# A change to a kernel

A Trainium2 kernel in raw Bass. Each change is traced through the code before it is run; then its result is given, and at the end why.

## The inputs

The reference program's inputs, by name, type and shape:

~~~text
L0_attn_x: float32 [32, 512, 256]
L0_attn_Wq: float32 [256, 256]
L0_attn_bq: float32 [256]
L0_attn_Wk: float32 [256, 256]
L0_attn_bk: float32 [256]
L0_attn_Wv: float32 [256, 256]
L0_attn_bv: float32 [256]
L0_attn_Wp: float32 [256, 256]
L0_attn_bp: float32 [256]
L0_attn_Wo: float32 [256, 256]
L0_attn_bo: float32 [256]
L0_attn_u: float32 [1, 16, 1, 16]
L0_attn_v: float32 [1, 16, 1, 16]
L0_ffn_gate_w: float32 [256, 8]
L0_ffn_w1: float32 [8, 256, 1024]
L0_ffn_w2: float32 [8, 1024, 256]
~~~

## The kernel

This version passes the check below. Parts that the changes do not touch are left out, as marked.

~~~python
from contextlib import ExitStack
import numpy as np
import concourse.bass as bass
from concourse import mybir
ALU = mybir.AluOpType
ACT = mybir.ActivationFunctionType
F32 = mybir.dt.float32
F32R = mybir.dt.float32r
BF16 = mybir.dt.bfloat16
U32 = mybir.dt.uint32
AX_X = mybir.AxisListType.X
P = 128
D = 256
DC = D // P
B = 32
S = 512
TT = S // P
H = 16
HD = D // H
NQ = 4
QH = H // NQ
GH = 2
ROWS = P // GH
COPIES = ROWS // HD
MH = P // HD
NE = 8
F = 1024
FC = F // P
CAP = 2 * S // NE
HALF = B // 2
GB = 4
# ... lines 32 to 35 left out
def wait(eng, sem, value):
    if isinstance(value, int) and value <= 0:
        return
    eng.wait_ge(sem, value)
def wait_alone(eng, sem, value):
    wait(eng, sem, value)
    if not isinstance(value, int):
        eng.nop(nofuse=True)
class Shared:
    def __init__(self, nc, ctx):
        def sb(name, words, dt=F32):
            return ctx.enter_context(nc.sbuf_tensor(name, [P, words], dt))
        self.ident = sb("ident", P)
# ... lines 49 to 76 left out
def shape_constants():
# ... lines 78 to 82 left out
    ident = np.eye(P, dtype=np.float32)
    first_row = (np.arange(2)[None, :] * HALF + np.arange(P)[:, None] // NE).astype(np.float32) * np.float32(S)
    picks_high = ((1, 1, 0, 0), (1, 0, 1, 0))
    spread = np.zeros((P, 2, 2, P), np.float32)
    for head in range(MH):
        for kind in range(2):
            for copy in range(COPIES):
                row = head % GH * ROWS + copy * HD
                spread[head * HD:(head + 1) * HD, kind, 1 - picks_high[kind][copy], row:row + HD] = np.eye(HD)
    return sinusoid, ident, first_row, spread
def attention_phase(nc, x, gate_w, w, w1, w2, consts, xn_d, xt_d, xs_d, att_d, sums_d, shared):
    sin_d, ident_d, first_row_d, spread_d = consts
    NS = 4
    PACK = P // 4
# ... lines 97 to 99 left out
    LAG = 2
    NX = 8
    NW = 4
    BH = 2 * H
    QUADS = 2 * NQ
    GROUPS = BH // GH
    NG8 = H // GH
    TILES = BH // MH
    QUERIES, KEYS = 0, 1
    ITERS = B // 2
    with ExitStack() as ctx:
        m = Memory(nc, ctx, "att")
        ident, picks, chosen = shared.ident, shared.picks, shared.chosen
        w1s, w2s = shared.weights()
        xg = shared.tokens()
        spread_at = (QH // GH * HD, QH // GH * HD + MH // GH * P + HD)
        spread_back = (QH // GH * HD, HD)
        spread = m.sb("spread", [P, spread_at[1] + MH // GH * P], F32R)
# ... lines 118 to 122 left out
        shifted = m.sb("shifted", [P, NX, TT, S])
        wst = shifted[:, 1].rearrange("p t s -> p (t s)").rearrange("p (k c n) -> p k c n", k=4, c=DC)
        sinus = shifted[:, 0].rearrange("p t s -> p (t s)")[:, 0:DC * S].rearrange("p (c s) -> p c s", c=DC)
        flat = shifted[:, :, :, :].rearrange("p k t s -> p (k t s)")
# ... lines 127 to 134 left out
        kc = m.sb("kc", [P, 2, S], F32R)
        qu = m.sb("qu", [P, 2, S], F32R)
        qv = m.sb("qv", [P, 2, S], F32R)
        kd = m.sb("kd", [P, 2, S], F32R)
        val = m.sb("val", [P, 2, TT, H, HD + 1])
        xo = shared.ring[:, :].rearrange("p (k t c) -> p k t c", k=NW, t=TT)
        mn = m.sb("mn", [P, NX, TT])
        pt = m.sb("pt", [P, TT, S])
        osb = m.sb("osb", [P, 2, QH, P])
        rows = shared.gathered[:, DC * S:(DC + 2) * S].rearrange("p (h s) -> p h s", h=2)
        best = m.sb("best", [P, 2, CAP])
        first_row = m.sb("first_row", [P, 2])
        scores_t = pt[:, 0:2]
        probs = pt[:, 2:4].rearrange("p h (t r) -> p h t r", t=TT)
        small = osb[:, :, :, :].rearrange("p k h t -> p (k h t)")
        top, den, inv = (small[:, k * P:(k + 1) * P] for k in range(3))
        gw = small[:, 3 * P:3 * P + DC * (2 * PACK - NE)].rearrange("p (c n) -> p c n", c=DC)
        stats = small[:, 4 * P:4 * P + NS * TT * 6].rearrange("p (n t k) -> p n t k", n=NS, t=TT)
        mv = small[:, 5 * P:5 * P + NS * TT * 2].rearrange("p (n t k) -> p n t k", n=NS, t=TT)
        sd = small[:, 6 * P:6 * P + NS * TT].rearrange("p (n t) -> p n t", n=NS)
        rstd = small[:, 6 * P + NS * TT:6 * P + 2 * NS * TT].rearrange("p (n t) -> p n t", n=NS)
        eps = small[:, 7 * P:7 * P + 1]
        where = chosen[:, :].bitcast(U32).rearrange("p (h r) -> p h r", h=2)
        token = picks[:, :].bitcast(F32).rearrange("p (h r) -> p h r", h=2)
# ... lines 159 to 164 stand in the diff
        qn_k = qn[:, 1]
        op = m.ps("op", [P, S])
        mp = m.ps("mp", [P, S])
        bias_k, bias_p = vectors[:, 1], vectors[:, 2]
        gate_in = m.sem("gate_in")
        padded = m.sem("padded")
        spread_zero = m.sem("spread_zero")
        eps_set = m.sem("eps_set")
        x_in = [m.sem(f"x_in{s}") for s in range(NS)]
        stat = m.sem("stat")
        aggr = m.sem("aggr")
        root = m.sem("root")
        recip = m.sem("recip")
        normed = m.sem("normed")
        turned = m.sem("turned")
        copied = m.sem("copied")
        scored = m.sem("scored")
        kept = m.sem("kept")
        xn_stored = [m.sem(f"xn_stored{s}") for s in range(NS)]
        xt_stored = [m.sem(f"xt_stored{s}") for s in range(NS)]
        by_token = m.sem("by_token")
        step = m.sem("step")
        exped = m.sem("exped")
        by_expert = m.sem("by_expert")
        row = m.sem("row")
# ... lines 190 to 228 left out
        x_written = [m.sem(f"x_written{k}") for k in range(NX)]
        x_shifted = [m.sem(f"x_shifted{k}") for k in range(NX)]
# ... lines 231 to 233 left out
        t_full = m.sem("t_full")
        t_out_dve = m.sem("t_out_dve")
        t_out_act = m.sem("t_out_act")
# ... lines 237 to 239 left out
        def even_group(kk, last):
            g = kk // GH + 1
            return g if kk % GH == 0 and not (last and g >= GROUPS) else None
        def odd_group(kk, last):
            g = (kk + 7) // GH
            return g if kk % GH == 1 and not (last and g >= GROUPS) else None
        def query_tile(kk, last):
            t = (kk + 3) // MH + 1
            return t if kk % MH == 5 and not (last and t >= TILES) else None
        def key_tile(kk, last):
            t = (kk - 3) // MH + 1
            return t if kk % MH == 3 and not (last and t >= TILES) else None
        def values_at(kk, last):
            half = {9: 0, H - 1: 1}.get(kk % H)
            return (kk // H + 1, half) if half is not None and not (last and kk // H + 1 >= 2) else None
# ... lines 255 to 259 left out
        def of_slot(kk):
            return kk % NX, kk // NX
        def of_head(kk):
            j = kk % GH
            return slice(j * ROWS, (j + 1) * ROWS)
        with nc.Block() as block:
            @block.sync
            def _(sp):
# ... lines 268 to 279 left out
                sp.dma_start(ident[:, :], ident_d).then_inc(gate_in, 16)
# ... lines 281 to 286 left out
                for kind in range(2):
                    for k in range(MH // GH):
                        rows = slice(k * GH * HD, (k + 1) * GH * HD)
                        at = spread_at[kind] + k * P
                        sp.dma_start(spread[rows, at:at + P].bitcast(F32), spread_d[rows, kind, 0]).then_inc(const_in, 16)
# ... lines 292 to 308 left out
                def write_x(i, kk):
                    slot, turn = of_slot(kk)
                    wait_alone(sp, x_shifted[slot], (i * (BH // NX) + turn) * 16)
                    for half in range(2):
                        rows = slice(2 * half, 2 * half + 2)
                        wait_alone(sp, x_out, (i * BH + kk) * 2 + half + 1)
                        sp.dma_start(xs_d[slot].rearrange("(p t c) -> p t c", t=TT, c=S + 1)[:, rows], xo[:, kk % NW, rows]).then_inc(x_written[slot], 16)
                def store_o(i, q):
                    wait_alone(sp, o_out, i * QUADS + q + 1)
                    at = bass.ds(i * 2 + q // NQ, 1)
                    dst = att_d[at].rearrange("o (q h v) t -> (o q) v h t", q=NQ, h=QH)
                    for t in range(TT):
                        sp.dma_start(dst[q % NQ, :, :, t * P:(t + 1) * P], osb[32 * t:32 * t + HD, q % 2]).then_inc(o_stored[q % 2], 16)
                    for t in range(TT):
                        row = 32 * t + HD
                        sp.dma_start(sums_d[at].rearrange("o (q h) t -> (o q) h t", q=NQ)[q % NQ:q % NQ + 1, :, t * P:(t + 1) * P],
# ... lines 325 to 330 left out
                def body(i):
                    first = isinstance(i, int) and i == 0
                    last = isinstance(i, int) and i == ITERS - 1
                    for kk in range(BH):
# ... lines 335 to 338 left out
                        if kk % QH == 0 and not (first and kk < 2 * QH):
                            store_o(i, kk // QH - 2)
                        if last and kk == BH - 2:
                            for k in range(NX):
                                sp.wait_ge(x_written[k], B * H // NX * 32)
                            load_first(sp, w1, 0, w1s).then_inc(shared.w1_in, 16)
                            load_second(sp, w2, 0, w2s).then_inc(shared.w2_in, 16)
                for i in range(ITERS):
                    body(i)
                store_o(ITERS - 1, QUADS - 2)
                store_o(ITERS - 1, QUADS - 1)
# ... lines 350 to 352 left out
            def _(pool):
                pool.memset(spread[:, :].bitcast(F32), 0.0).then_inc(spread_zero, 1)
                pool.memset(val[:, :, :, :, :], 0.0).then_inc(ones_set, 1)
                wait_alone(pool, ones_set, 1)
                pool.memset(val[:, :, :, :, HD:HD + 1], 1.0).then_inc(ones_set, 1)
# ... lines 358 to 362 left out
                def split_queries(v, k, spread_full, high, low):
                    wait_alone(pool, spread_full, v * (MH // GH))
                    pool.tensor_copy(by_tile(qc[:, k, 0]), in_order(qn[:, k])).then_inc(high, 1)
                    wait_alone(pool, high, v + 1)
                    pool.tensor_tensor(by_tile(qc[:, k, 1]), in_order(qn[:, k]), by_tile(qc[:, k, 0].bitcast(F32)),
                                       ALU.subtract).then_inc(low, 1)
# ... lines 369 to 376 left out
                def keys(i, t):
                    v = i * TILES + t
                    wait_alone(pool, k_kept, v + 1)
                    wait_alone(pool, kd_full, v * (MH // GH))
# ... lines 381 to 383 left out
                def split_xt(b, s):
                    wait_alone(pool, xt_in, (b + 1) * 16)
                    wait_alone(pool, q_full, (b - 1) * (H // MH))
                    wait_alone(pool, k_full, (b - 1) * (H // MH))
# ... lines 388 to 391 left out
                def read_x(i, kk):
                    slot, turn = of_slot(kk)
                    wait_alone(pool, x_written[slot], (i * (BH // NX) + turn + 1) * 32)
                    wait_alone(pool, t_full, (i * BH + kk - NX + 1) * TT)
                    pool.dma_start(shifted[:, slot], xs_d[slot][S:S + S * S].rearrange("(p t c) -> p t c", t=TT, c=S)).then_inc(x_shifted[slot], 16)
# ... lines 397 to 400 left out
                keys(0, 0)
# ... lines 402 to 412 left out
                def body(i):
                    last = isinstance(i, int) and i == ITERS - 1
                    for kk in range(BH):
                        t = kk // MH + 1
                        if not (last and kk + LEAD - 2 >= BH):
                            read_x(i, kk + LEAD - 2)
                        if kk % MH == 4 and not (last and t >= TILES):
                            keys(i, t)
                        if kk % MH == 5 and not (last and t >= TILES):
                            with_u(i, t)
                        if kk % MH == 6 and t % 2 and not last:
                            split_xt(i * 2 + 2 + t // 2, t // 2)
                        if kk % MH == MH - 1 and not (last and t + 1 >= TILES):
                            with_v(i, t + 1)
                for i in range(ITERS):
# ... lines 428 to 437 left out
            def _(act):
# ... lines 439 to 442 left out
                def copy_turned(b):
                    act.wait_ge(turned, b + 1)
                    wait(act, xt_stored[b % NS], b // NS * 16)
                    wait(act, scored, b - NS + 1)
                    act.activation(xts[:, b % NS].rearrange("p c (q t) -> p c q t", t=TT),
                                   quad[:, b % 2].rearrange("p c (t q) -> p c q t", t=TT), ACT.Copy).then_inc(copied, 1)
# ... lines 449 to 451 left out
                def keep_queries(i, t):
                    v = i * TILES + t
                    act.wait_ge(q_full, v + 1)
                    wait(act, qu_low, v)
                    wait(act, qv_low, v)
                    wait(act, k_low, v)
# ... lines 458 to 464 left out
                for b in range(B):
# ... lines 466 to 471 left out
                        keep_positions(b - 3)
                    if b == 5:
                        act.activation(wqkv[:, 0], wst[:, 0:3], ACT.Copy).then_inc(w_high, 1)
                    if 6 <= b < 6 + NG8 // 2:
                        g = 2 * (b - 6) + 1
                        act.wait_ge(p_spread, g + 1)
                        act.activation(pos[:, g], op[:, :], ACT.Copy).then_inc(p_out_act, 1)
                    if b == 22:
                        act.wait_ge(biased, 2)
                        keep_queries(0, 0)
                    if b == 25:
                        keep_keys(0, 0)
                copy_turned(B - 1)
                def x_evacuate(i, kk, half):
                    if half == 0 and not (isinstance(i, int) and i * BH + kk < NW):
                        slot, turn = of_slot(kk - NW)
                        act.wait_ge(x_written[slot], (i * (BH // NX) + turn + 1) * 32)
                    act.wait_ge(x_full, (i * BH + kk) * 2 + half + 1)
                    act.activation(xo[:, kk % NW, 2 * half:2 * half + 2, 1:S + 1], xp[:, :, :], ACT.Copy).then_inc(x_out, 1)
                def exponential(i, kk, t):
                    act.wait_ge(added, (i * BH + kk) * TT + t + 1)
                    act.activation(shifted[:, kk % NX, t], shifted[:, kk % NX, t], ACT.Exp, bias=mn[:, kk % NX, t:t + 1],
                                   scale=-1.0).then_inc(exp_done, 1)
                def t_evacuate(i, kk):
# ... lines 496 to 502 stand in the diff
                    wait(act, o_stored[q % 2], (u - q % 2) * (TT * 16))
                    act.activation(osb[:, q % 2].rearrange("p h t -> p (h t)"), op[:, :], ACT.Copy).then_inc(o_out, 1)
                act.wait_ge(edge_set, 1)
                for k in range(LEAD - 1):
                    x_evacuate(0, k, 0)
                    x_evacuate(0, k, 1)
                    if k == 0:
                        act.wait_ge(scored, B)
                        act.activation(scores_t, tp[:, :, :], ACT.Copy).then_inc(kept, 1)
                act.wait_ge(step, 2)
                act.activation(p3, p3, ACT.Exp).then_inc(exped, 1)
                x_evacuate(0, LEAD - 1, 0)
                x_evacuate(0, LEAD - 1, 1)
                keep_queries(0, 1)
                exponential(0, 0, 0)
                def body(i):
                    first = isinstance(i, int) and i == 0
                    last = isinstance(i, int) and i == ITERS - 1
                    for kk in range(BH):
                        positions = not (last and kk + LEAD >= BH)
                        queries = query_tile(kk - 1, last) if kk else None
                        keys = key_tile(kk - 1, last) if kk else None
                        if not (first and kk == 0):
                            exponential(i, kk - 1, 1)
# ... lines 527 to 529 left out
                        if keys is not None:
                            keep_keys(i, keys)
                        if positions:
                            x_evacuate(i, kk + LEAD, 0)
                        if not (first and kk == 0):
# ... lines 535 to 538 left out
                        if not (first and kk < LAG):
                            t_evacuate(i, kk - LAG)
                        if kk % QH == 2 and not (first and kk < QH):
                            o_evacuate(i, kk // QH - 1)
                for i in range(ITERS):
                    body(i)
                for t in range(1, TT):
                    exponential(ITERS, -1, t)
                for k in range(LAG):
                    t_evacuate(ITERS, k - LAG)
                o_evacuate(ITERS - 1, QUADS - 1)
            @block.vector
            def _(dve):
# ... lines 552 to 560 left out
                def normalise(b):
# ... lines 562 to 565 left out
                    wait(dve, xn_stored[k], b // NS * 16)
                    wait(dve, turned, b - NS + 1)
                    for t in range(TT):
                        ins = dve.tensor_scalar(xn[:, k, t], xin[:, k, t], mv[:, k, t, 0:1], rstd[:, k, t:t + 1], ALU.subtract, ALU.mult)
                    ins.then_inc(normed, 1)
# ... lines 571 to 574 left out
                def qv_evacuate(i, g):
                    v = i * GROUPS + g
                    dve.wait_ge(qv_full, v + 1)
                    wait(dve, x_full, (v - 1) * GH * 2)
                    dve.tensor_copy(qv[:, g % 2], mp[:, :]).then_inc(qv_out, 1)
                def qu_evacuate(i, g):
                    v = i * GROUPS + g
                    dve.wait_ge(qu_full, v + 1)
                    wait(dve, s_full, (v - 1) * GH * TT)
                    dve.tensor_copy(qu[:, g % 2], mp[:, :]).then_inc(qu_out, 1)
                def kd_evacuate(i, g):
                    v = i * GROUPS + g
                    dve.wait_ge(kd_full, v + 1)
                    wait(dve, s_full, (v - 1) * GH * TT)
                    dve.tensor_copy(kd[:, g % 2], mp[:, :]).then_inc(kd_out, 1)
                def stage_v(i, bb, half):
                    b = i * 2 + bb
                    dve.wait_ge(v_full, b * 2 + half + 1)
                    wait(dve, o_full, (b - 1) * H)
                    dve.tensor_tensor(val[:, bb % 2, 2 * half:2 * half + 2, :, 0:HD],
                                      mp[:, :].rearrange("p (t h v) -> p t h v", t=2, h=H),
                                      bv[:, :].rearrange("p (h v) -> p h v", h=H).unsqueeze(1).to_broadcast([P, 2, H, HD]),
                                      ALU.add).then_inc(v_ready, 1)
                def add(i, kk, t):
                    n = i * BH + kk
                    if t == 0:
                        slot, turn = of_slot(kk)
                        wait_alone(dve, x_shifted[slot], (i * (BH // NX) + turn + 1) * 16)
                    wait_alone(dve, s_full, n * TT + t + 1)
                    dve.tensor_tensor_reduce(out=shifted[:, kk % NX, t], in0=sp_[:, t % 2], in1=shifted[:, kk % NX, t], scale=-0.25,
                                             scalar=-NEG, op0=ALU.add, op1=ALU.min,
# ... lines 606 to 615 stand in the diff
                    wait(dve, taken[h], 3 * k + j // 2)
                    if j < 2:
                        dve.max(best[:, h, eight], rows[:, h]).then_inc(taken[h], 1)
                    elif j < 4:
                        dve.max_index(where[:, h, eight], best[:, h, eight], rows[:, h]).then_inc(taken[h], 1)
                    else:
                        dve.match_replace(rows[:, h], best[:, h, eight], rows[:, h], -1.0).then_inc(taken[h], 1)
                def list_tokens():
                    for h in range(2):
                        dve.wait_ge(taken[h], 3 * (CAP // 8))
                        dve.tensor_copy(token[:, h], where[:, h]).then_inc(listed, 1)
                    for h in range(2):
                        dve.wait_ge(listed, h + 1)
                        dve.tensor_scalar(token[:, h], token[:, h], first_row[:, h:h + 1], None, ALU.add).then_inc(listed, 1)
                def keep_lists():
                    dve.wait_ge(back, 1)
                    dve.tensor_copy(picks[:, :], mp[:, 0:2 * P]).then_inc(picked, 1)
                    dve.tensor_copy(chosen[:, :], mp[:, 2 * P:4 * P]).then_inc(picked, 1)
                statistics(0)
                for b in range(B):
                    if b + 1 < B:
                        statistics(b + 1)
                    normalise(b)
                    if b == 2:
                        dve.wait_ge(const_in, 16 * CONST_LOADS)
# ... lines 641 to 677 left out
                dve.tensor_copy(rows[:, :, :], tp[:, :, :]).then_inc(row, 1)
                dve.wait_ge(row, 1)
                def body(i):
                    first = isinstance(i, int) and i == 0
                    last = isinstance(i, int) and i == ITERS - 1
                    for kk in range(BH):
                        even, odd = even_group(kk, last), odd_group(kk, last)
                        values = values_at(kk, last)
                        turning = not (first and kk < LAG)
                        add(i, kk, 1)
                        add(i, kk, 2)
                        if turning:
                            t_evacuate(i, kk - LAG, 0)
                            t_evacuate(i, kk - LAG, 1)
# ... lines 692 to 698 left out
                        if turning:
                            t_evacuate(i, kk - LAG, 2)
# ... lines 701 to 711 left out
                for i in range(ITERS):
                    body(i)
                for k in range(LAG):
                    for t in range(TT - 1):
                        t_evacuate(ITERS, k - LAG, t)
            @block.tensor
            def _(pe):
                def turn_batch(b):
                    pe.wait_ge(normed, b + 1)
                    wait(pe, copied, b - 1)
                    for c in range(DC):
                        for t in range(TT):
                            ins = pe.transpose(quad[:, b % 2, c, t * P:(t + 1) * P], xn[:, b % NS, t, c * P:(c + 1) * P], ident[:, :])
                    ins.then_inc(turned, 1)
                def score(b):
                    pe.wait_ge(copied, b + 1)
                    group, v = b // 4, b % 4
                    of_group = slice(group % 4 * PACK, (group % 4 + 1) * PACK)
                    for c in range(DC):
                        ins = pe.matmul(tp[of_group, group // 4, :], gw[:, c, PACK - NE - v * NE:2 * PACK - NE - v * NE],
                                        xts[:, b % NS, c, :], start=(v == 0 and c == 0), stop=(v == 3 and c == DC - 1))
                    ins.then_inc(scored, 1)
                def project_positions(c):
                    for k in range(DC):
                        ins = pe.matmul((mp, op)[c][:, :], wst[:, 3, k, c * P:(c + 1) * P], sinus[:, k, :], start=(k == 0), stop=(k == DC - 1))
# ... lines 737 to 745 stand in the diff
                    else:
                        wait(pe, p_out_dve, g // 2)
                    c = g * GH // MH
                    spread_out((mp, op)[g % 2][:, :], KEYS, g, qc[:, c, 0], qc[:, c, 1]).then_inc(p_spread, 1)
                def project(k, t, sem):
                    s = t // DC % 2
                    for n, (wi, xi) in enumerate(SPLITS):
                        for c in range(DC):
                            ins = pe.matmul(mp[:, :], wqkv[:, wi, k, c, t % DC * P:(t % DC + 1) * P], xt[:, s, xi, c, :],
                                            start=(n == 0 and c == 0), stop=(n == 2 and c == DC - 1))
                    ins.then_inc(sem, 1)
                def project_q(i, t):
                    pe.wait_ge(xt_low, i * 2 + t // DC + 1)
                    project(0, t, q_full)
                def project_k(i, t):
                    project(1, t, k_full)
                def project_v(i, bb, half):
                    s = bb % 2
                    for t in range(2):
                        tok = (2 * half + t) * P
                        for n, (wi, xi) in enumerate(SPLITS):
                            for c in range(DC):
                                ins = pe.matmul(mp[:, t * D:(t + 1) * D], xt[:, s, xi, c, tok:tok + P], wqkv[:, wi, 2, c, :],
                                                start=(n == 0 and c == 0), stop=(n == 2 and c == DC - 1))
                    ins.then_inc(v_full, 1)
                def spread_qv(i, g):
                    v = i * TILES + g // (MH // GH)
# ... lines 773 to 775 left out
                def spread_qu(i, g):
                    v = i * TILES + g // (MH // GH)
# ... lines 778 to 780 left out
                def spread_kd(i, g):
                    t = g // (MH // GH)
# ... lines 783 to 785 left out
                def odd_done(i, kk, last):
                    v_done = i * 4 + 2 + 2 * ((kk + 1) // H) + (1 if (kk + 1) % H > 9 else 0)
                    if kk % MH == 5 and query_tile(kk, last) is not None:
                        pe.wait_ge(q_kept, (i * TILES + query_tile(kk, last) + 1) * 2)
                    elif kk % MH == 3 and key_tile(kk, last) is not None:
# ... lines 791 to 795 left out
                    elif odd_group(kk, last) is not None:
                        pe.wait_ge(qv_out, i * GROUPS + odd_group(kk, last) + 1)
                def position(i, kk, t):
                    n = i * BH + kk
                    if t == 0:
                        pe.wait_ge(qv_out, i * GROUPS + kk // GH + 1)
                    if t % 2 == 0:
                        wait(pe, x_out, n * 2 + t // 2)
                    rows = of_head(kk)
                    ins = pe.matmul(xp[:, t % 2, :], qv[rows, kk // GH % 2, t * P:(t + 1) * P], pos[rows, kk // GH % NG8, :], start=True, stop=True)
                    if t % 2:
                        ins.then_inc(x_full, 1)
                def content(i, kk, t):
                    n = i * BH + kk
                    if t == 0:
                        pe.wait_ge(qu_out, i * GROUPS + kk // GH + 1)
                        pe.wait_ge(kd_out, i * GROUPS + kk // GH + 1)
                    wait(pe, added, n * TT + t - 1)
                    rows = of_head(kk)
                    pe.matmul(sp_[:, t % 2, :], qu[rows, kk // GH % 2, t * P:(t + 1) * P], kd[rows, kk // GH % 2, :],
                              start=True, stop=True).then_inc(s_full, 1)
                def scores(i, kk, half, last):
                    for t in (2 * half, 2 * half + 1):
                        ck, ct = (kk, t + 1) if t < TT - 1 else (kk + 1, 0)
                        if not (last and ck >= BH):
# ... lines 821 to 836 stand in the diff
                    if kk % QH == 0:
# ... lines 838 to 845 stand in the diff
                                            pt[:, c, t * P:(t + 1) * P], start=(c == 0), stop=(c == TT - 1))
                    ins.then_inc(o_full, 1)
                pe.wait_ge(gate_in, 32)
                for b in range(B):
                    turn_batch(b)
                    if b:
                        score(b - 1)
                    if b == 2:
                        pe.wait_ge(const_in, 16 * CONST_LOADS)
                    if b in (2, 3):
                        project_positions(b - 2)
                    if 6 <= b < 6 + NG8 // 2:
                        pe.wait_ge(p_low, DC)
                        spread_positions(2 * (b - 6))
                        spread_positions(2 * (b - 6) + 1)
                    if b == 14:
                        pe.wait_ge(w_low, 1)
                        pe.wait_ge(xt_low, 1)
                        pe.wait_ge(p_out_dve, NG8 // 2)
                        project_v(0, 0, 0)
                    if b == 17:
                        pe.wait_ge(v_ready, 1)
                        project_v(0, 0, 1)
                    if b == 20:
                        pe.wait_ge(v_ready, 2)
# ... lines 871 to 893 left out
                for h in range(2):
                    for t in range(TT):
                        ins = pe.transpose(gate[:, h, t], scores_t[:, h, t * P:(t + 1) * P], ident[:, :])
                ins.then_inc(by_token, 1)
                pe.wait_ge(qv_out, 4)
                spread_kd(0, 0)
                for t in range(TT):
                    position(0, 4, t)
                pe.wait_ge(kd_out, 1)
                spread_qu(0, 0)
                pe.wait_ge(qu_out, 1)
                project_q(0, 1)
                pe.wait_ge(step, 2)
                content(0, 0, 0)
                pe.wait_ge(step, 5)
                for h in range(2):
                    for t in range(TT):
                        ins = pe.transpose(tp[:, h, t * P:(t + 1) * P], probs[:, h, t], ident[:, :])
                ins.then_inc(by_expert, 1)
                pe.wait_ge(q_kept, 4)
                pe.wait_ge(row, 1)
                def body(i):
                    first = isinstance(i, int) and i == 0
                    last = isinstance(i, int) and i == ITERS - 1
                    for kk in range(BH):
                        even, odd = even_group(kk, last), odd_group(kk, last)
                        values = values_at(kk, last)
                        turning = not (first and kk < LAG)
                        scores(i, kk, 0, last)
                        if not (first and kk < LAG + 1):
# ... lines 924 to 930 stand in the diff
                            if kk and odd_group(kk - 1, last) is None:
                                pe.wait_ge(qu_out, i * GROUPS + even)
                            spread_kd(i, even)
                        if odd is not None:
                            pe.wait_ge(qu_out, i * GROUPS + even_group(kk - 1, last) + 1)
# ... lines 936 to 943 stand in the diff
                        if odd is not None:
                            pe.wait_ge(qv_out, i * GROUPS + odd + 1)
                        if query_tile(kk, last) is not None:
                            project_q(i, query_tile(kk, last))
                        if key_tile(kk, last) is not None:
                            project_k(i, key_tile(kk, last))
                        if values:
                            project_v(i, *values)
                        if lists_at(i, kk):
                            pe.wait_ge(listed, 4)
                            for h in range(2):
                                pe.transpose(mp[:, h * P:(h + 1) * P], token[:, h], ident[:, :])
                                ins = pe.transpose(mp[:, (2 + h) * P:(3 + h) * P], best[:, h], ident[:, :])
                            ins.then_inc(back, 1)
                for i in range(ITERS):
# ... lines 959 to 966 stand in the diff
    MIX = 1
    with ExitStack() as ctx:
        m = Memory(nc, ctx, "ffn")
        ident = shared.ident
        picks = shared.picks[:, :].rearrange("p (b e) -> p b e", e=NE)
        probs = shared.chosen[:, :].rearrange("p (b e) -> p b e", e=NE)
        w1s, w2s = shared.weights()
        rest = shared.ring[:, DC * F + FC * D:]
        ys = rest[:, 0:2 * GB * D].rearrange("p (s k d) -> p s k d", s=2, k=GB)
        zero = rest[:, 2 * GB * D:2 * GB * D + TT * D]
        hf = rest[:, 2 * GB * D + TT * D:2 * GB * D + TT * D + 2 * S].rearrange("p (k s) -> p k s", k=2)
        xg = shared.tokens()
        w1_in, w2_in, x_in = shared.w1_in, shared.w2_in, shared.x_in
        w1p = m.sb("w1p", [P, 2, DC, F], F32R)
        w2p = m.sb("w2p", [P, 2, FC, D], F32R)
        xp = m.sb("xp", [P, 2, 2, DC, GB * CAP], F32R)
        hp = m.sb("hp", [P, 2, 2, FC, S], F32R)
        sums = m.sb("sums", [P, B * H * S // P])
        wo = m.sb("wo", [P, DC, D])
        bob = m.sb("bob", [P, D])
        heads = m.sb("heads", [P, 2 * 2, DC, S])
        tokens = m.sb("tokens", [P, 2 * 2, TT, D])
        yb = m.sb("yb", [P, 2, TT, D], BF16)
        att, inv = heads[:, 0:2], heads[:, 2:4]
# ... lines 991 to 1037 left out
        with nc.Block() as block:
            @block.sync
            def _(sp):
# ... lines 1041 to 1048 left out
                for g in range(NG):
                    rows = ffn_d[g * GB * S:(g + 1) * GB * S].rearrange("(p k r) d -> p k (r d)", p=P, r=TT)
                    sp.dma_start(rows, zero.unsqueeze(1).to_broadcast([P, GB * S // P // TT, TT * D])).then_inc(zeroed[g], 16)
# ... lines 1052 to 1057 left out
                def load_mid(b, s):
                    wait_alone(sp, a_full, b - 1)
                    sp.dma_start(att[:, s], att_d[bass.ds(b, 1)].rearrange("o (c p) t -> p (o c) t", p=P)).then_inc(m_in[s], 16)
                    for c in range(DC):
                        of_c = inv_d[bass.ds(b, 1), c * (H // DC):(c + 1) * (H // DC)]
                        sp.dma_start(inv[:, s, c], of_c.rearrange("o h t -> (o h) t").unsqueeze(1).to_broadcast([H // DC, HD, S])
# ... lines 1064 to 1069 left out
                def load_mids(g):
# ... lines 1071 to 1073 left out
                    wait(sp, stored[g % 2], g // 2 * GB * 16)
                    for k in range(GB):
                        sp.dma_start(result(g, k), mid_d[g * GB + k].rearrange("(p t) d -> p t d", p=P)).then_inc(t_in[g % 2], 16)
                def load_sums(g):
                    sp.wait_ge(y_stored[g % 2], ((NE - 1) * NG // 2 + g // 2 + 1) * GB * 16)
                    for k in range(GB):
                        b = g * GB + k
                        wait(sp, rounded, (g - 1) * GB + k + 1)
# ... lines 1082 to 1147 left out
            def _(act):
                def split_w1(e, f):
                    wait(act, up_full, (e * NG - 1) * FC + f + 1)
                    act.wait_ge(w1_in, (e + 1) * 16)
                    cols = slice(f * P, (f + 1) * P)
                    act.activation(w1p[:, 0, :, cols], w1s[:, :, cols], ACT.Copy).then_inc(w1_high, 1)
                def split_w2(e, half):
                    wait(act, (y_half, y_full)[half], e * NG * GB)
                    act.wait_ge(w2_in, (e + 1) * 16)
                    rows = slice(half * FC // 2, (half + 1) * FC // 2)
                    act.activation(w2p[:, 0, rows], w2s[:, rows, :], ACT.Copy).then_inc(w2_high, 1)
                def split_x(e, g):
                    t = e * NG + g
                    act.wait_ge(x_turned, t + 1)
                    wait(act, up_full, (t - 1) * FC)
                    act.activation(xp[:, g % 2, 0], tx[:, :, :], ACT.Copy).then_inc(x_high, 1)
                def round_sum(g, k):
                    b = g * GB + k
                    act.wait_ge(r_in[k], (g + 1) * 16)
                    wait(act, summed, b - 1)
                    act.activation(yb[:, k % 2], ysum[:, k], ACT.Copy).then_inc(rounded, 1)
                def body(e, mixing=False):
                    last = isinstance(e, int) and e == NE - 1
                    for g in range(NG):
                        t = e * NG + g
                        for f in range(FC):
                            act.wait_ge(up_full, t * FC + f + 1)
                            if f == 0:
                                wait(act, y_full, (t - 1) * GB)
                            act.activation(hp[:, g % 2, 0, f], up[:, f % 4], ACT.Gelu_apprx_tanh).then_inc(h_high, 1)
                            wait(act, h_low, t * FC + f - 1)
# ... lines 1179 to 1195 left out
            def _(dve):
# ... lines 1197 to 1200 left out
                def y_evacuate(e, g, k):
                    t = e * NG + g
                    dve.wait_ge(y_full, t * GB + k + 1)
                    if k == 0:
                        wait(dve, y_stored[g % 2], (e * (NG // 2) + g // 2) * (GB * 16))
                    prob = probs[:, g % NG * GB + k, bass.ds(e + g // NG, 1)]
                    dve.tensor_scalar(ys[:, g % 2, k], yp[:, k % 2, 0:D], prob, None, ALU.mult).then_inc(y_out, 1)
                def split_w1(e, f):
                    dve.wait_ge(w1_high, e * FC + f + 1)
                    cols = slice(f * P, (f + 1) * P)
                    dve.tensor_tensor(w1p[:, 1, :, cols], w1s[:, :, cols], w1p[:, 0, :, cols].bitcast(F32), ALU.subtract).then_inc(w1_low, 1)
                def split_w2(e, half):
                    dve.wait_ge(w2_high, e * 2 + half + 1)
                    rows = slice(half * FC // 2, (half + 1) * FC // 2)
                    dve.tensor_tensor(w2p[:, 1, rows], w2s[:, rows, :], w2p[:, 0, rows].bitcast(F32), ALU.subtract).then_inc(w2_low, 1)
                def mid_evacuate(b, s):
                    dve.wait_ge(biased, b + 1)
                    dve.wait_ge(a_full, b + 1)
                    wait(dve, m_stored[s], (b // 2) * 16 if isinstance(b, int) else (b - s) * 8)
# ... lines 1220 to 1225 left out
                def body(e, mixing=False):
                    first = isinstance(e, int) and e == 0
                    last = isinstance(e, int) and e == NE - 1
                    for g in range(NG):
                        t = e * NG + g
                        for f in range(FC):
# ... lines 1232 to 1236 left out
                            if f % 2 and not (first and g == 0):
# ... lines 1238 to 1246 left out
                        if g == 1 and first:
# ... lines 1248 to 1259 left out
            def _(pe):
                def down(e, g, k, half):
                    t = e * NG + g
                    if half == 0:
                        if k == 0:
                            pe.wait_ge(h_low, (t + 1) * FC)
                        wait(pe, y_out, t * GB + k - 1)
                    if k == 0:
                        pe.wait_ge(w2_low, e * 2 + half + (1 if g >= 0 else -1))
                    for f in range(4 * half, 4 * half + 4):
                        for s, (hi, wi) in enumerate(SPLITS):
                            ins = pe.matmul(yp[:, k % 2, 0:D], hp[:, g % 2, hi, f, k * CAP:(k + 1) * CAP], w2p[:, wi, f, :],
                                            start=(f == 0 and s == 0), stop=(f == FC - 1 and s == 2))
                    ins.then_inc((y_half, y_full)[half], 1)
                def times_wo(e, g, b):
                    pe.wait_ge(divided, b + 1)
                    pe.wait_ge(x_low, e * NG + g + 2)
                    for t in range(TT):
                        for c in range(DC):
                            ins = pe.matmul(ap[:, t], att[:, g % 2, c, t * P:(t + 1) * P], wo[:, c], start=(c == 0), stop=(c == DC - 1))
                    ins.then_inc(a_full, 1)
                def turn(e, g, after_mix=None):
                    t = e * NG + g
                    pe.wait_ge(x_in[g % 2], (e * (NG // 2) + g // 2 + 1) * (GB * 16))
                    wait(pe, x_low, t)
                    if after_mix is not None:
                        wait(pe, m_out, after_mix + 1)
                    for c in range(DC):
                        for k in range(GB):
                            ins = pe.transpose(tx[:, c, k * CAP:(k + 1) * CAP], xg[:, g % 2, k, c * P:(c + 1) * P], ident[:, :])
                    ins.then_inc(x_turned, 1)
                def body(e, mixing=False):
                    first = isinstance(e, int) and e == 0
# ... lines 1293 to 1295 left out
                    for g in range(NG):
                        t = e * NG + g
                        pe.wait_ge(x_low, t + 1)
                        for f in range(FC):
                            if g == 0:
                                pe.wait_ge(w1_low, e * FC + f + 1)
                            wait(pe, h_full, t * FC + f - 3)
                            for s, (wi, xi) in enumerate(SPLITS):
                                for c in range(DC):
                                    ins = pe.matmul(up[:, f % 4, :], w1p[:, wi, c, f * P:(f + 1) * P], xp[:, g % 2, xi, c, :],
                                                    start=(s == 0 and c == 0), stop=(s == 2 and c == DC - 1))
                            ins.then_inc(up_full, 1)
                            if f == 1 and not (last and g == NG - 1):
                                turn(e, g + 1, (e - MIX) * NG + g - 1 if mix_at(e, mixing) else None)
                            if f == 5 and mix_at(e, mixing):
                                times_wo(e, g, (e - MIX) * NG + g)
                            if not (first and g == 0):
                                down(e, g - 1, f // 2, f % 2)
                turn(0, 0)
# ... lines 1315 to 1318 left out
def build(nc, x, Wq, bq, Wk, bk, Wv, bv, Wp, bp, Wo, bo, u, v, gate_w, w1, w2, out):
    names = ("sinusoid", "ident", "first_row", "spread")
# ... lines 1321 to 1323 left out
    ffn_d = nc.dram_tensor("ffn_d", [B * S, D], F32).ap()
# ... lines 1325 to 1331 left out
    with ExitStack() as ctx:
        shared = Shared(nc, ctx)
        attention_phase(nc, x, gate_w, weights, w1, w2, (c["sinusoid"], c["ident"], c["first_row"], c["spread"]), xn_d, xt_d, xs_d,
# ... lines 1335 to 1357 left out
~~~

## The check

Each version is built for the chip and then run in the instruction-level simulator with its race detector on. The run must end, and the outputs must be finite and agree with the reference within bounds. A version can fail by a data race, a semaphore race, a deadlock, NaN or inf, wrong values, a read of memory that it has not written, or a refusal by the build. The simulator fills memory that was never written with NaN and refuses most reads of bytes that still belong to an earlier tile.

## Change 1, to the kernel above

~~~diff
--- before.py
+++ after.py
@@ -159,6 +159,9 @@
         quad = m.ps("quad", [P, 2, 2, S])
         xp, sp_ = quad[:, 0], quad[:, 1]
         tp = m.ps("tp", [P, 2, S])
+        def turned_to(half, r):
+            by_rows = pt[:, 2 * half:2 * half + 2].rearrange("p c (t r n) -> p (c t) r n", t=TT, r=2)
+            return by_rows[:, :, r]
         gate = sp_.rearrange("p h (t r) -> p h t r", t=TT)
         g3 = gate.rearrange("p h t (b e) -> p (h t b) e", e=NE)
         p3 = probs.rearrange("p h t (b e) -> p (h t b) e", e=NE)
@@ -496,7 +499,7 @@
                     n = i * BH + kk
                     act.wait_ge(t_full, (n + 1) * TT)
                     wait(act, o_full, n)
-                    act.activation(pt[:, TT - 1], tp[:, 1], ACT.Copy).then_inc(t_out_act, 1)
+                    act.activation(turned_to(1, 1), tp[:, 1], ACT.Copy).then_inc(t_out_act, 1)
                 def o_evacuate(i, q):
                     u = i * QUADS + q
                     act.wait_ge(o_full, (u + 1) * QH)
@@ -606,10 +609,10 @@
                                              accum_out=mn[:, kk % NX, t:t + 1]).then_inc(added, 1)
                 def t_evacuate(i, kk, t):
                     n = i * BH + kk
-                    dve.wait_ge(t_full, n * TT + t + 1)
+                    dve.wait_ge(t_full, n * TT + (2, 2, 4)[t])
                     if t == 0:
                         wait(dve, o_full, n)
-                    dve.tensor_copy(pt[:, t], tp[:, t % 2]).then_inc(t_out_dve, 1)
+                    dve.tensor_copy(turned_to(t // 2, t % 2), tp[:, t % 2]).then_inc(t_out_dve, 1)
                 def pick(n):
                     k, j = divmod(n, 6)
                     h, eight = j % 2, slice(8 * k, 8 * k + 8)
@@ -737,9 +740,11 @@
                     ins.then_inc(p_full, 1)
                 def spread_out(bank, kind, g, high, low):
                     at = spread_at[kind] + g % (MH // GH) * P
-                    pe.matmul(bank, spread[:, at:at + P], high, start=True, stop=False)
+                    half = g % (MH // GH) * GH * HD // ROWS
+                    rows = slice(half * ROWS, (half + 1) * ROWS)
+                    pe.matmul(bank, spread[rows, at:at + P], high[rows], start=True, stop=False)
                     at = at - spread_back[kind]
-                    return pe.matmul(bank, spread[:, at:at + P], low, start=False, stop=True)
+                    return pe.matmul(bank, spread[rows, at:at + P], low[rows], start=False, stop=True)
                 def spread_positions(g):
                     if g % 2:
                         wait(pe, p_out_act, g // 2)
@@ -821,16 +826,22 @@
                             content(i, ck, ct)
                         if not (last and kk + LEAD >= BH):
                             position(i, kk + LEAD, t)
-                def turn(i, kk, c):
+                def turn(i, kk, half):
                     n = i * BH + kk
                     pe.wait_ge(exp_done, (n + 1) * TT)
-                    if c == 1:
+                    if half == 0:
+                        wait(pe, t_out_dve, n * (TT - 1))
                         wait(pe, t_out_act, n)
                     else:
-                        wait(pe, t_out_dve, n * (TT - 1) + max(c - 1, 0))
-                    for t in range(TT):
-                        ins = pe.transpose(tp[:, c % 2, t * P:(t + 1) * P], shifted[:, kk % NX, t, c * P:(c + 1) * P], ident[:, :])
-                    ins.then_inc(t_full, 1)
+                        pe.wait_ge(t_out_dve, n * (TT - 1) + 2)
+                    for c in range(2):
+                        keys = slice((2 * half + c) * P, (2 * half + c + 1) * P)
+                        for t in range(TT):
+                            at = slice((c * TT + t) * ROWS, (c * TT + t + 1) * ROWS)
+                            low = pe.transpose(tp[:, 0, at], shifted[0:ROWS, kk % NX, t, keys], ident[0:ROWS, 0:ROWS])
+                            high = pe.transpose(tp[:, 1, at], shifted[ROWS:P, kk % NX, t, keys], ident[ROWS:P, ROWS:P])
+                    low.then_inc(t_full, 1)
+                    high.then_inc(t_full, 1)
                 def times_values(i, kk):
                     n = i * BH + kk
                     pe.wait_ge(v_ready, (i * 2 + kk // H + 1) * 2)
@@ -838,8 +849,8 @@
                         wait(pe, o_out, i * QUADS + kk // QH)
                     for c in range(TT):
                         if c < TT - 1:
-                            pe.wait_ge(t_out_dve, n * (TT - 1) + c + 1)
-                        else:
+                            pe.wait_ge(t_out_dve, n * (TT - 1) + (2, 2, 3)[c])
+                        if c >= 2:
                             pe.wait_ge(t_out_act, n + 1)
                         for t in range(TT):
                             ins = pe.matmul(op[32 * t:32 * t + HD + 1, kk % QH * P:(kk % QH + 1) * P], val[:, kk // H % 2, c, kk % H, :],
@@ -924,7 +935,6 @@
                             times_values(i, kk - LAG - 1)
                         if turning:
                             turn(i, kk - LAG, 0)
-                            turn(i, kk - LAG, 1)
                         if even is not None:
                             if not (first and kk == 0):
                                 odd_done(i, kk - 1, last)
@@ -936,8 +946,7 @@
                             spread_qv(i, odd)
                         scores(i, kk, 1, last)
                         if turning:
-                            turn(i, kk - LAG, 2)
-                            turn(i, kk - LAG, 3)
+                            turn(i, kk - LAG, 1)
                         if even is not None:
                             pe.wait_ge(kd_out, i * GROUPS + even + 1)
                             spread_qu(i, even)
@@ -959,8 +968,8 @@
                     body(i)
                 times_values(ITERS, -LAG - 1)
                 for k in range(LAG):
-                    for t in range(TT):
-                        turn(ITERS, k - LAG, t)
+                    for half in range(2):
+                        turn(ITERS, k - LAG, half)
                     times_values(ITERS, k - LAG)
 CONST_LOADS = 2 + 2 * (P // HD // GH) + 4 + 5 + 1
 def ffn_phase(nc, x, Wo, bo, w1, w2, xn_d, shared, ffn_d, att_d, sums_d, inv_d, mid_d, out):
~~~

### Trace

1. Hunks in order.
 - New helper `turned_to(half, r)`: a strided view of `pt[:, 2*half:2*half+2]`.
 - ACT `t_evacuate`: destination becomes `turned_to(1, 1)`; source bank `tp[:, 1]` and semaphore `t_out_act` stay.
 - DVE `t_evacuate`: the wait on `t_full` becomes `n*TT + (2, 2, 4)[t]`; destination becomes `turned_to(t//2, t%2)`.
 - `spread_out`: both matmuls contract over 64 partitions instead of 128.
 - `turn`: 16 transposes of 64 rows per half, into both `tp` banks, with two increments of `t_full`; new waits.
 - `times_values`: new counts on `t_out_dve`, and `t_out_act` from c = 2.
 - `body` and the tail: two `turn` calls per head instead of four.

2. Does the helper name the right elements? P = 128, ROWS = 64, TT = 4, S = 512. In `"p c (t r n) -> p (c t) r n"`, n = 512/(4·2) = 64. c steps 512 and t steps 128, so (c t) merges into 8 steps of 128. With r fixed the view is [128, 8, 64], 512 elements. In `turn`, `at` starts at (c·4+t)·64, so the bank holds eight blocks of 64 in the same c, t order. Block c=1, t=2, r=1 of half 0 lands at `pt[:, 1, 2*128+64 : 2*128+128]`. Its source is `shifted[64:128, slot, 2, 128:256]`: queries 64..127 of t = 2, keys of tile 1. The old layout had those queries at the same place. The values match.

3. Is a copy from [128, 512] to [128, 8, 64] legal? Each side has 512 fp32 elements per partition, dim 0 steps a whole row, and the PSUM source is contiguous. The destination is SBUF, fp32, aligned. The engine sees start and step/count pairs. The printed engine copies mostly give both sides one shape, so a shape check in a builder would matter here; no printed line shows one. In the attention code `osb` is flattened before its copy, which leaves the doubt open rather than settling it. A residual risk remains, without a line that makes it a refusal.

4. Are the transposes legal? `in` is [64, 128], identity [64, 64], output [128, 64]: `in.T @ identity` gives that. `ident[ROWS:P, ROWS:P]` is the lower diagonal block of `np.eye(P)`, an identity. Data and identity both start at partition 64 for `high` and at 0 for `low`, so each sits in its own row tile. `content` already contracts over the same 64-row slices.

5. Could two row tiles collide in one bank? The Trainium skill's PSUM page says that TensorE writes from different row tiles into one bank at the same time raise a collision. `low` writes only `tp[:, 0]` and `high` only `tp[:, 1]`; `tp` is [P, 2, S] fp32, so each index is one 2 KiB bank. Within a bank every writer is the same row tile. Each transpose is complete in itself, so cleared written bits destroy no partial sum. Closed by the split of the destination index.

6. What do the `t_full` increments mean? Per half: `low.then_inc`, then `high.then_inc`, from the last pair. The TensorE page says matmuls complete in program order, row-tiled ones included, so count n·4+1 means bank 0 full, n·4+2 both. For n = 0 the DVE waits 2, 2, 4; for n = 7 it waits 30, 30, 32. The ACT wait `(n+1)*TT` gives 4 and 32. For the last n = 511 half 1 ends at 2048, as `(n+1)*TT` asks. `read_x` waits `(i*BH+kk-NX+1)*TT`, still the last read of that head's `shifted` slot. The total per head is unchanged.

7. Can a half overwrite an unread bank? For n = 1, half 0 waits `t_out_dve` 3 and `t_out_act` 1: head 0's t = 2 copy (bank 0) and the ACT copy (bank 1) are complete. Half 1 waits `t_out_dve` 5, which is head 1's t = 0 and t = 1 copies, one per bank. For n = 0 half 0's waits vanish, and `pe.wait_ge(row, 1)` stands before `body`, after the DVE copy of `tp` into `rows`. In half 1 the DVE reads bank 0 and ACT bank 1, so those two engines do not meet either.

8. Is `pt` guarded? DVE t = 0 waits `o_full` n, and t = 1, 2 follow on its queue; ACT waits `o_full` n itself. That count marks `times_values` of head n−1 finished. The first writes replace `scores_t` and `probs`; their transposes precede `by_expert`, and the DVE copy into `rows` before its body consumes the later `tp`. Readers: c = 0 and 1 wait n·3+2, c = 2 waits n·3+3 and `t_out_act` n+1, c = 3 keeps the ACT wait while the DVE count was met at c = 2. `pt[:, 2]` mixes a DVE part and an ACT part, and both are awaited before its first read. The two writers interleave at disjoint 64-column blocks.

9. Can the new waits form a cycle? PE half 0 in trip kk waits for head n−1's copies; `times_values(i, kk - LAG - 1)` just before it waits for the same ones. DVE t = 0 and t = 1 need half 0 only, which needs nothing from them. PE half 1 comes after `scores(i, kk, 1, last)` and needs `t_out_dve` n·3+2; the old c = 3 turn, at the same place, needed it as well. DVE t = 2 now needs both increments of half 1, whose transposes follow directly with no wait in between. ACT had already waited for all four. In the tail, `turn` 0, `turn` 1, `times_values` match the DVE loop over t and the ACT call. No cycle on the printed lines.

10. Does `spread_out` lose terms? HD = 16, GH = 2, MH//GH = 4. `half` = g%4·32//64: 0, 0, 1, 1. Group g's nonzero rows of `spread` are 32·(g%4)..+32, inside rows 0..63 for 0 and 1, inside 64..127 for 2 and 3. The low window moves left 32 (queries) or 16 (keys) columns, into the preceding block's tail. For kind 0 the stored copies are 0 and 1, columns 0..31 and 64..95, so 96..127 are zero. For kind 1 they are 0 and 2, ending at column 111, so 112..127 are zero. For g%4 = 2 the preceding block's rows are 32..63, and dropping them drops zeros. The sum is the same.

11. Does the row tile of `spread_out` bring a bank conflict? High and low matmuls of a group use one row slice, so the accumulation stays in one row tile. Successive groups alternate `mp` and `op` in the position phase, with `p_out_act` or a `p_out_dve` wait before reuse. In the body `spread_qu` follows `kd_out`, and `spread_qv` follows `qu_out`, so an `mp` writer starts after the earlier one was copied out. `position` and `content` write `xp` and `sp_`, other banks. Some guard lines of the spread calls are left out, but the printed waits cover the reuse.

12. Weighing: the riskiest new access is the paired row-tile transposes into `tp`, closed by one bank per row half and by half 1's wait for `t_out_dve` n·3+2. The unequal shapes of step 3 are the remaining doubt. The forecast is that the version passes.

Verdict before the run: it passes the check (chance of passing: 83 in 100).

### Result

The version passed the check. It also gave the right result on a Trainium2 chip.

## Why change 1 passed

A near version failed with a data race:

~~~text
PsumBankConflict: PSUM bank conflict (core 0): PE WRITE(att_tp) and the earlier PE WRITE(att_tp) both use PSUM bank 4, partitions 0-31, and nothing orders them: the earlier instruction is PE instruction #464 and engine PE is only synchronized with PE instructions through #453. PSUM collision: two Tensor Engine matmuls from different row tiles (stationary operands at SBUF partitions 0 and 64, tiling mode 64x128) write the same PSUM bank quadrant (partitions 0-127 and 0-127) without ordering. The PE array runs different row tiles of one tiling mode concurrently; on trn2 this is NRT error 1004 (PSUM_COLLISION) at 4 or more fp32 columns per matmul and silently wrong sums at 1-2 columns.
[cut]
~~~

From that version to this one:

~~~diff
--- before.py
+++ after.py
@@ -160,4 +160,7 @@
         xp, sp_ = quad[:, 0], quad[:, 1]
         tp = m.ps("tp", [P, 2, S])
+        def turned_to(half, r):
+            by_rows = pt[:, 2 * half:2 * half + 2].rearrange("p c (t r n) -> p (c t) r n", t=TT, r=2)
+            return by_rows[:, :, r]
         gate = sp_.rearrange("p h (t r) -> p h t r", t=TT)
         g3 = gate.rearrange("p h t (b e) -> p (h t b) e", e=NE)
@@ -497,5 +500,5 @@
                     act.wait_ge(t_full, (n + 1) * TT)
                     wait(act, o_full, n)
-                    act.activation(pt[:, TT - 1], tp[:, 1], ACT.Copy).then_inc(t_out_act, 1)
+                    act.activation(turned_to(1, 1), tp[:, 1], ACT.Copy).then_inc(t_out_act, 1)
                 def o_evacuate(i, q):
                     u = i * QUADS + q
@@ -607,8 +610,8 @@
                 def t_evacuate(i, kk, t):
                     n = i * BH + kk
-                    dve.wait_ge(t_full, n * TT + t + 1)
+                    dve.wait_ge(t_full, n * TT + (2, 2, 4)[t])
                     if t == 0:
                         wait(dve, o_full, n)
-                    dve.tensor_copy(pt[:, t], tp[:, t % 2]).then_inc(t_out_dve, 1)
+                    dve.tensor_copy(turned_to(t // 2, t % 2), tp[:, t % 2]).then_inc(t_out_dve, 1)
                 def pick(n):
                     k, j = divmod(n, 6)
@@ -824,12 +827,6 @@
                         if not (last and kk + LEAD >= BH):
                             position(i, kk + LEAD, t)
-                def turn_half(kk, c, t, rows):
-                    first_token = t * P + rows.start
-                    return pe.transpose(tp[:, c % 2, first_token:first_token + ROWS], shifted[rows, kk % NX, t, c * P:(c + 1) * P],
-                                        ident[rows, rows])
                 def turn(i, kk, half):
                     n = i * BH + kk
-                    low, high = slice(0, ROWS), slice(ROWS, P)
-                    first, second = 2 * half, 2 * half + 1
                     pe.wait_ge(exp_done, (n + 1) * TT)
                     if half == 0:
@@ -838,12 +835,12 @@
                     else:
                         pe.wait_ge(t_out_dve, n * (TT - 1) + 2)
-                    for t in range(TT):
-                        turn_half(kk, first, t, low)
-                        turn_half(kk, second, t, high)
-                    for t in range(TT):
-                        of_first = turn_half(kk, first, t, high)
-                        of_second = turn_half(kk, second, t, low)
-                    of_first.then_inc(t_full, 1)
-                    of_second.then_inc(t_full, 1)
+                    for c in range(2):
+                        keys = slice((2 * half + c) * P, (2 * half + c + 1) * P)
+                        for t in range(TT):
+                            at = slice((c * TT + t) * ROWS, (c * TT + t + 1) * ROWS)
+                            low = pe.transpose(tp[:, 0, at], shifted[0:ROWS, kk % NX, t, keys], ident[0:ROWS, 0:ROWS])
+                            high = pe.transpose(tp[:, 1, at], shifted[ROWS:P, kk % NX, t, keys], ident[ROWS:P, ROWS:P])
+                    low.then_inc(t_full, 1)
+                    high.then_inc(t_full, 1)
                 def times_values(i, kk):
                     n = i * BH + kk
@@ -853,6 +850,6 @@
                     for c in range(TT):
                         if c < TT - 1:
-                            pe.wait_ge(t_out_dve, n * (TT - 1) + c + 1)
-                        else:
+                            pe.wait_ge(t_out_dve, n * (TT - 1) + (2, 2, 3)[c])
+                        if c >= 2:
                             pe.wait_ge(t_out_act, n + 1)
                         for t in range(TT):
~~~

The easiest place to break is the pair of 64-row transposes in `turn`. Data at `shifted[0:ROWS, ...]` and `shifted[ROWS:P, ...]` sits in two row tiles, which the PE array may run at once. The skill page on PSUM and the message give the same deciding rule: two row tiles of one tiling mode must not write one bank quadrant without ordering.

The passing code ties each bank to one tile within `turn`. `low` always targets `tp[:, 0, at]` and `high` always `tp[:, 1, at]`.

The near version chose the bank by key tile, `tp[:, c % 2, ...]`. Its first loop put `low` rows in bank 0 of `tp` and `high` rows in bank 1; its second loop swapped them with no wait between. `quad` takes four banks, so the message's `att_tp` bank 4 is likely `tp[:, 0]`. The message names tiles at partitions 0 and 64 and PE synchronized only through #453, before #464.

Splitting the bank by query half forces the layout repair in `turned_to`, which spreads each bank into 64-column blocks of two `pt` tiles. The counts `(2, 2, 3)[c]`, with `if c >= 2:` on `t_out_act`, follow. Reuse of a bank is held by `wait(pe, t_out_dve, n * (TT - 1))`, `wait(pe, t_out_act, n)` and the half 1 wait for `n * (TT - 1) + 2`.

The trace in hindsight. The forecast was right. Step 5 decided it: it asked whether row tiles meet in a bank and closed that on the destination index, which is exactly what the near version lacks. One phrase there is false as worded: "Within a bank every writer is the same row tile". That holds inside `turn`; before `body`, `score` and the transposes of `probs` write `tp` with 128 rows, and `pe.wait_ge(row, 1)`, quoted in step 7, stands between. The counts in steps 6, 7 and 8 and the column ranges in step 10 recount correctly. The pass settles step 3's doubt about a [128, 512] source with a [128, 8, 64] destination. Step 11 leaned partly on unprinted guards of the spread calls.

To carry over. When a change splits full-height transposes or matmuls into row tiles, list the row tile, tiling mode and PSUM bank quadrant of every write not yet covered by a PE wait or an explicit drain, and check that no bank quadrant is written by two row tiles of one tiling mode; then recheck the consumers' layout and counts.
